# A change to a kernel

A Trainium2 kernel in Tile for eight cores. Each change is traced through the code before it is run; then its result is given, and at the end why.

## The reference

~~~python
import numpy as np
import jax
import jax.numpy as jnp
def _softmax(x, axis=-1):
    return jax.nn.softmax(x, axis=axis)
def _gelu(x):
    return jax.nn.gelu(x, approximate=True)
def _silu(x):
    return jax.nn.silu(x)
def _sigmoid(x):
    return jax.nn.sigmoid(x)
def _layernorm(x, axis=-1, eps=1e-05):
    m = jnp.mean(x, axis=axis, keepdims=True)
    v = jnp.var(x, axis=axis, keepdims=True)
    return (x - m) / jnp.sqrt(v + eps)
def _scatter_add(tgt, idx, src, axis=0):
    return tgt.at[idx].add(src)
def _segment_sum(src, seg, n):
    return jax.ops.segment_sum(src, seg, n)
kernel_name = 'mk_recurrent_d1_jaxref_r8_442af5'
def setup_float32(seed: int=0):
    np.random.seed(seed)
    _w = jnp.asarray
    def _L0_attn_setup():
        import jax, jax.numpy as jnp
        import numpy as np
        B, T, D = (1, 256, 512)
        H, G = (32, 8)
        HD = D // H
        REP = H // G
        KV_DIM = 2 * HD * G
        key = jax.random.key(0)
        k0, k1, k2, k3 = jax.random.split(key, 4)
        x = jax.random.normal(k0, (B, T, D), dtype=jnp.float32)
        Wq = jax.random.normal(k1, (D, D), dtype=jnp.float32) * 0.02
        Wkv = jax.random.normal(k2, (D, KV_DIM), dtype=jnp.float32) * 0.02
        Wo = jax.random.normal(k3, (D, D), dtype=jnp.float32) * 0.02
        bo = jnp.zeros((D,), dtype=jnp.float32)
        return {'x': x, 'Wq': Wq, 'Wkv': Wkv, 'Wo': Wo, 'bo': bo}
    _L0_attn_in = _L0_attn_setup()
    def _L0_ffn_setup():
        import jax, jax.numpy as jnp
        import numpy as np
        D_MODEL = 512
        D_HIDDEN = 1376
        RANK = 16
        BATCH, SEQ = (2, 256)
        def _matmul_lora(x, w, a, b, scale=1.0):
            out = jnp.einsum('bsd,hd->bsh', x, w)
            out = out + jnp.einsum('bsr,hr->bsh', jnp.einsum('bsd,rd->bsr', x, a), b) * scale
            return out
        key = jax.random.key(0)
        ks = jax.random.split(key, 10)
        s = 0.02
        return {'x': jax.random.normal(ks[0], (BATCH, SEQ, D_MODEL), jnp.float32), 'gate_w': jax.random.normal(ks[1], (D_HIDDEN, D_MODEL), jnp.float32) * s, 'up_w': jax.random.normal(ks[2], (D_HIDDEN, D_MODEL), jnp.float32) * s, 'down_w': jax.random.normal(ks[3], (D_MODEL, D_HIDDEN), jnp.float32) * s, 'gate_a': jax.random.normal(ks[4], (RANK, D_MODEL), jnp.float32) * s, 'gate_b': jax.random.normal(ks[5], (D_HIDDEN, RANK), jnp.float32) * s, 'up_a': jax.random.normal(ks[6], (RANK, D_MODEL), jnp.float32) * s, 'up_b': jax.random.normal(ks[7], (D_HIDDEN, RANK), jnp.float32) * s, 'down_a': jax.random.normal(ks[8], (RANK, D_HIDDEN), jnp.float32) * s, 'down_b': jax.random.normal(ks[9], (D_MODEL, RANK), jnp.float32) * s}
    _L0_ffn_in = _L0_ffn_setup()
    _d = {'L0_attn_x': _L0_attn_in['x'], 'L0_attn_Wq': _L0_attn_in['Wq'], 'L0_attn_Wkv': _L0_attn_in['Wkv'], 'L0_attn_Wo': _L0_attn_in['Wo'], 'L0_attn_bo': _L0_attn_in['bo'], 'L0_ffn_gate_w': _L0_ffn_in['gate_w'], 'L0_ffn_up_w': _L0_ffn_in['up_w'], 'L0_ffn_down_w': _L0_ffn_in['down_w'], 'L0_ffn_gate_a': _L0_ffn_in['gate_a'], 'L0_ffn_gate_b': _L0_ffn_in['gate_b'], 'L0_ffn_up_a': _L0_ffn_in['up_a'], 'L0_ffn_up_b': _L0_ffn_in['up_b'], 'L0_ffn_down_a': _L0_ffn_in['down_a'], 'L0_ffn_down_b': _L0_ffn_in['down_b']}
    _x0 = _d['L0_attn_x']
    _d['L0_attn_x'] = jax.random.normal(jax.random.fold_in(jax.random.key(0), 1), (2, 1024, 512), dtype=_x0.dtype)
    del _x0
    return _d
def reference_float32(L0_attn_x, L0_attn_Wq, L0_attn_Wkv, L0_attn_Wo, L0_attn_bo, L0_ffn_gate_w, L0_ffn_up_w, L0_ffn_down_w, L0_ffn_gate_a, L0_ffn_gate_b, L0_ffn_up_a, L0_ffn_up_b, L0_ffn_down_a, L0_ffn_down_b):
    def _L0_attn_ref(x, Wq, Wkv, Wo, bo):
        import jax, jax.numpy as jnp
        import numpy as np
        B, T, D = (1, 256, 512)
        H, G = (32, 8)
        HD = D // H
        REP = H // G
        KV_DIM = 2 * HD * G
        b, t, d = x.shape
        q = jnp.dot(x, Wq).reshape(b, t, H, HD).transpose(0, 2, 1, 3)
        kv = jnp.dot(x, Wkv).reshape(b, t, G, 2, HD).transpose(2, 3, 0, 1, 4)
        k, v = (kv[:, 0], kv[:, 1])
        k = jnp.broadcast_to(k[:, :, None], (G, b, REP, t, HD)).reshape(b, H, t, HD)
        v = jnp.broadcast_to(v[:, :, None], (G, b, REP, t, HD)).reshape(b, H, t, HD)
        scores = jnp.einsum('bhqd,bhkd->bhqk', q, k)
        causal = jnp.triu(jnp.ones((t, t), dtype=bool), 1)
        scores = jnp.where(causal[None, None], -jnp.inf, scores)
        weights = jax.nn.softmax(scores * (1.0 / HD ** 0.5), axis=-1)
        ctx = jnp.einsum('bhqk,bhkd->bhqd', weights, v)
        ctx = ctx.transpose(0, 2, 1, 3).reshape(b, t, d)
        return jnp.dot(ctx, Wo) + bo
    def _L0_ffn_ref(x, gate_w, up_w, down_w, gate_a, gate_b, up_a, up_b, down_a, down_b):
        import jax, jax.numpy as jnp
        import numpy as np
        D_MODEL = 512
        D_HIDDEN = 1376
        RANK = 16
        BATCH, SEQ = (2, 256)
        def _matmul_lora(x, w, a, b, scale=1.0):
            out = jnp.einsum('bsd,hd->bsh', x, w)
            out = out + jnp.einsum('bsr,hr->bsh', jnp.einsum('bsd,rd->bsr', x, a), b) * scale
            return out
        gate = _matmul_lora(x, gate_w, gate_a, gate_b)
        up = _matmul_lora(x, up_w, up_a, up_b)
        hidden = jax.nn.silu(gate) * up
        out = _matmul_lora(hidden, down_w, down_a, down_b)
        return out
    x = L0_attn_x
    xn = _layernorm(x, axis=-1)
    s = _L0_attn_ref(xn, L0_attn_Wq, L0_attn_Wkv, L0_attn_Wo, L0_attn_bo)
    g = _silu(_L0_ffn_ref(xn, L0_ffn_gate_w, L0_ffn_up_w, L0_ffn_down_w, L0_ffn_gate_a, L0_ffn_gate_b, L0_ffn_up_a, L0_ffn_up_b, L0_ffn_down_a, L0_ffn_down_b))
    x = x + s * g
    return x
_drawn_inputs = setup_float32
def setup_float32(seed=0):
    import zlib
    import numpy as np
    out = dict(_drawn_inputs(seed))
    spreads = {'L0_attn_bo': (0.0, 0.8)}
    factors = {'L0_attn_Wq': 8.0,
     'L0_attn_Wkv': 8.0,
     'L0_attn_Wo': 8.0,
     'L0_ffn_gate_w': 8.0,
     'L0_ffn_up_w': 8.0,
     'L0_ffn_down_w': 8.0,
     'L0_ffn_gate_a': 8.0,
     'L0_ffn_gate_b': 8.0,
     'L0_ffn_up_a': 8.0,
     'L0_ffn_up_b': 8.0,
     'L0_ffn_down_a': 8.0,
     'L0_ffn_down_b': 8.0}
    for name, (base, spread) in spreads.items():
        noise = np.random.default_rng([zlib.crc32(name.encode()), seed]).standard_normal(out[name].shape)
        drawn = base * np.exp(spread * noise) if base else spread * noise
        out[name] = jnp.asarray(drawn.astype(out[name].dtype))
    for name, factor in factors.items():
        out[name] = (out[name] * factor).astype(out[name].dtype)
    return out
def setup_inputs():
    return {k: jnp.asarray(v).astype(jnp.bfloat16) for k, v in setup_float32(0).items()}
def reference(**inputs):
    out = reference_float32(**{k: v.astype(jnp.float32) for k, v in inputs.items()})
    return jax.tree.map(lambda v: v.astype(jnp.bfloat16), out)
~~~

## The kernel

This version passes the check below.

~~~python
import concourse.bass as bass
import concourse.tile as tile
from concourse import mybir
BF = mybir.dt.bfloat16
F16 = mybir.dt.float16
F32 = mybir.dt.float32
ALU = mybir.AluOpType
ACTF = mybir.ActivationFunctionType
PSUM = bass.MemoryType.PSUM
D = 512
HID = 1376
SH = HID // 8
RANK = 16
NT = 11
SBW = 2 * 4 * SH + NT * 64
SHIFT = 320.0
EPS = 1e-5
GROUPS = [list(range(8))]
def input_shard_spec():
    return {}
def hw(t):
    return 128 if t < 10 else HID - 1280
def kernel(tc: tile.TileContext, ins: dict, outs: list) -> None:
    nc = tc.nc
    ins = {k: v[:] for k, v in ins.items()}
    x = ins["L0_attn_x"]
    out = outs[0][:]
    pid = nc.partition_id()
    c = pid % 4
    b = pid // 4
    with (
        tc.tile_pool(name="const", bufs=1) as cp,
        tc.tile_pool(name="work", bufs=2) as wp,
        tc.tile_pool(name="pp", bufs=6) as pp,
        tc.tile_pool(name="ps_s", bufs=2, space=PSUM) as ps_s,
        tc.tile_pool(name="ps_a", bufs=2, space=PSUM) as ps_a,
        tc.tile_pool(name="ps_m", bufs=2, space=PSUM) as ps_m,
        tc.manual_schedule(),
    ):
        ve, ac, gp, pe = nc.vector, nc.scalar, nc.gpsimd, nc.tensor
        xown = cp.tile([128, 2, 512], BF, name="xown")
        xv = x.rearrange("b (t i f) d -> b f i t d", t=2, i=128, f=4)
        nc.sync.dma_start(out=xown[:, 0, :], in_=xv[bass.ds(b, 1), bass.ds(c, 1), :, 0, :])
        ac.dma_start(out=xown[:, 1, :], in_=xv[bass.ds(b, 1), bass.ds(c, 1), :, 1, :])
        wkv = cp.tile([128, 4, 256], BF, name="wkv")
        nc.sync.dma_start(out=wkv[:], in_=ins["L0_attn_Wkv"].rearrange("(k p) n -> p k n", p=128))
        wq = cp.tile([128, 4, 512], BF, name="wq")
        ac.dma_start(out=wq[:], in_=ins["L0_attn_Wq"].rearrange("(k p) n -> p k n", p=128))
        gw, ga, gb = {}, {}, {}
        for n in ("gate", "up"):
            gw[n] = cp.tile([86, 2, 512], BF, name=f"{n}w")
            ga[n] = cp.tile([16, 512], BF, name=f"{n}a")
            gb[n] = cp.tile([86, 2, 16], BF, name=f"{n}b")
        dw = cp.tile([64, HID], BF, name="dw")
        da = cp.tile([16, HID], BF, name="da")
        db = cp.tile([64, 16], BF, name="db")
        wo = cp.tile([128, 8, 512], BF, name="wo")
        def fsl(n):
            return ins[n][bass.ds(pid * SH, SH), :].rearrange("(f p) d -> p f d", p=86)
        for n in ("gate", "up"):
            nc.sync.dma_start(out=gb[n][:], in_=fsl(f"L0_ffn_{n}_b"))
            ac.dma_start(out=ga[n][:], in_=ins[f"L0_ffn_{n}_a"])
        nc.sync.dma_start(out=db[:], in_=ins["L0_ffn_down_b"][bass.ds(pid * 64, 64), :])
        for n in ("gate", "up"):
            nc.sync.dma_start(out=gw[n][:], in_=fsl(f"L0_ffn_{n}_w"))
        nc.sync.dma_start(out=dw[:], in_=ins["L0_ffn_down_w"][bass.ds(pid * 64, 64), :])
        nc.sync.dma_start(out=da[:], in_=ins["L0_ffn_down_a"])
        ones_f = cp.tile([128, 128], F32, name="ones_f")
        ident_f = cp.tile([128, 128], F32, name="ident_f")
        id16 = cp.tile([128, 128], F16, name="id16")
        idb = cp.tile([128, 128], BF, name="idb")
        epst = cp.tile([128, 1], F32, name="epst")
        rowi = cp.tile([128, 1], F32, name="rowi")
        mrow = cp.tile([128, 4, 32], F32, name="mrow")
        ve.memset(ones_f[:], 1.0)
        ve.memset(epst[:], EPS)
        gp.affine_select(
            out=ident_f[:], in_=ones_f[:], pattern=[[-1, 128]], compare_op=ALU.is_equal,
            fill=0.0, base=0, channel_multiplier=1,
        )
        for g in range(4):
            gp.iota(
                rowi[32 * g : 32 * g + 32, :], pattern=[[0, 1]], base=0, channel_multiplier=1,
                allow_small_or_imprecise_dtypes=True,
            )
        for g in range(4):
            gp.iota(
                mrow[32 * g : 32 * g + 32, :, :], pattern=[[1, 4], [4, 32]], base=-g, channel_multiplier=-4,
                allow_small_or_imprecise_dtypes=True,
            )
        ve.memset(wo[:], 0.0)
        wkvv = wkv[:].rearrange("p k (h g a e) -> p k h g a e", h=2, g=4, a=2)
        wk2 = cp.tile([128, 4, 4, 2, 16], BF, name="wk2")
        wv2 = cp.tile([128, 4, 2, 4, 16], BF, name="wv2")
        wq2 = cp.tile([128, 4, 2, 4, 4, 2, 16], BF, name="wq2")
        wqv = wq[:].rearrange("p k (g h r e) -> p k h r g e", g=4, h=2, r=4)
        wqz = wq2[:].rearrange("p k h r g z e -> p (k h r g z e)")
        vaug = cp.tile([128, 2, 8, 4, 32], F16, name="vaug")
        vz = vaug[:].rearrange("p b j g e -> p (b j g) e")
        gp.memset(wqz[:, 0:2048], 0.0)
        gp.memset(wqz[:, 2048:4096], 0.0)
        tab = cp.tile([128, 2, 4], F32, name="tab")
        sel = cp.tile([128, 4], F32, name="sel")
        m4 = cp.tile([128, 4, 32], BF, name="m4")
        mask = cp.tile([128, 32], BF, name="mask")
        selv = cp.tile([128, 64], F16, name="selv")
        esel = cp.tile([128, 4, 32], F32, name="esel")
        own, nown, e16, qb = (sel[:, i : i + 1] for i in range(4))
        xnT = cp.tile([128, 4, 256], F16, name="xnT")
        kT = [[cp.tile([128, 4, 128], F16, name=f"kT{h}{q}") for q in range(2)] for h in range(2)]
        qT = [[cp.tile([128, 4, 128], F16, name=f"qT{h}{t}") for t in range(2)] for h in range(2)]
        stats = cp.tile([128, 2, 6], F32, name="stats")
        mv = cp.tile([128, 2, 2], F32, name="mv")
        sd = cp.tile([128, 2], F32, name="sd")
        rs = cp.tile([128, 2], F32, name="rs")
        kb = cp.tile([128, 2], F32, name="kb")
        kvs = cp.tile([128, 2, 8, 32], F16, name="kvs")
        kraw = cp.tile([128, 8, 8, 32], F16, name="kraw")
        vraw = cp.tile([128, 8, 8, 32], F16, name="vraw")
        def place_wq(h):
            for rep in range(4):
                ve.tensor_copy(wq2[:, :, h, rep, :, bass.ds(b, 1), :].squeeze(3), wqv[:, :, h, rep])
        ve.tensor_copy(id16[:], ident_f[:])
        ve.tensor_copy(selv[:], id16[:, bass.ds(b * 64, 64)])
        for t in range(2):
            ve.bn_stats(stats[:, t, :], xown[:, t, :])
            ve.bn_aggr(mv[:, t, :], stats[:, t, :])
            ac.activation(sd[:, t : t + 1], mv[:, t, 1:2], ACTF.Sqrt, bias=epst[:])
        warm = cp.tile([128, 1], F32, name="warm")
        ac.activation(warm[:], sd[:, 1:2], ACTF.Exp, scale=-1.0)
        xns = []
        for t in range(2):
            ve.reciprocal(rs[:, t : t + 1], sd[:, t : t + 1])
            xn = wp.tile([128, 512], F16, name="xn")
            ve.tensor_scalar(
                xn[:], xown[:, t, :], mv[:, t, 0:1], rs[:, t : t + 1], op0=ALU.subtract, op1=ALU.mult
            )
            xns.append(xn)
        for h in range(2):
            ve.tensor_copy(wk2[:, :, :, h, :], wkvv[:, :, h, :, 0, :])
        pts = []
        for t in range(2):
            pt = ps_m.tile([128, 4, 128], F16, name="mt", tag="m")
            for k in range(4):
                pe.transpose(pt[:, k, :], xns[t][:, k * 128 : k * 128 + 128], id16[:])
            pts.append(pt)
        ve.tensor_copy(xnT[:, :, 0:128], pts[0][:])
        ac.copy(xnT[:, :, 128:256], pts[1][:])
        for h in range(2):
            ve.tensor_copy(wv2[:, :, h, :, :], wkvv[:, :, h, :, 1, :])
        place_wq(0)
        kf = kvs[:].rearrange("p a j s -> p a (j s)")
        pk = []
        for a, w in enumerate((wk2, wv2)):
            p_ = ps_m.tile([128, 256], F32, name="mk", tag="m")
            for k in range(4):
                pe.matmul(
                    p_[:], w[:, k].rearrange("p a b e -> p (a b e)"), xnT[:, k, :], start=k == 0, stop=k == 3,
                )
            pk.append(p_)
        ve.tensor_copy(kf[:, 0, :], pk[0][:])
        ac.copy(kf[:, 1, :], pk[1][:])
        with tc.collective(replica_groups=GROUPS, shared_outs=[kraw[:], vraw[:]], sems=2) as cc:
            for a, dst in enumerate((kraw, vraw)):
                inc = cc.remote_dma_broadcast_einops(
                    dst[:], kvs[:, a], remote_sem=cc.sems[a], repeat="R p j s -> S p j R s"
                )
                cc.wait_inc(cc.sems[a], inc, acquire=[dst[:]])
        ve.tensor_scalar(tab[:, 0, 0:1], rowi[:], 16.0, None, op0=ALU.is_lt)
        ve.tensor_scalar(tab[:, 1, 0:1], rowi[:], 16.0, None, op0=ALU.is_ge)
        ve.tensor_scalar(tab[:, 0, 2:3], rowi[:], 16.0, None, op0=ALU.is_equal)
        ve.tensor_scalar(tab[:, 1, 2:3], rowi[:], 0.0, None, op0=ALU.is_equal)
        ve.tensor_scalar(tab[:, :, 1:2], tab[:, :, 0:1], -1.0, None, op0=ALU.mult)
        ve.tensor_scalar(tab[:, :, 3:4], tab[:, :, 2:3], -SHIFT, None, op0=ALU.mult)
        ve.tensor_copy(sel[:].unsqueeze(1), tab[:, bass.ds(b, 1), :])
        def q_mm(h, t):
            pq = ps_m.tile([128, 4, 128], F32, name="mq", tag="m")
            for rep in range(4):
                for k in range(4):
                    pe.matmul(
                        pq[:, rep, :], wq2[:, k, h, rep].rearrange("p g z e -> p (g z e)"),
                        xnT[:, k, 128 * t : 128 * t + 128], start=k == 0, stop=k == 3,
                    )
                if rep == 1:
                    yield
            if t == 0:
                ac.activation(qT[h][t][:], pq[:], ACTF.Identity, bias=qb)
            else:
                ve.tensor_scalar(qT[h][t][:], pq[:], qb, None, op0=ALU.add)
            yield
        def k_recv(h, q):
            if q == 0:
                ve.tensor_scalar(
                    kb[:, h : h + 1], kraw[:, 0, 4 * h, 0:1], nown, e16, op0=ALU.mult, op1=ALU.add
                )
            ve.tensor_scalar(
                kT[h][q][:].rearrange("p j (c s) -> p j c s", c=4),
                kraw[:, 4 * q : 4 * q + 4, 4 * h : 4 * h + 4, :], own, kb[:, h : h + 1], op0=ALU.mult, op1=ALU.add,
            )
        def v_recv(h, q):
            pv = ps_m.tile([128, 4, 64], F32, name="mvv", tag="m")
            for jj in range(4):
                pe.matmul(
                    pv[:, jj, :], vraw[:, 4 * q + jj, 4 * h : 4 * h + 4, :].rearrange("p c s -> p (c s)"),
                    selv[:], start=True, stop=True,
                )
            ve.tensor_copy(vaug[:, h, 4 * q : 4 * q + 4, :, 0:16], pv[:].rearrange("p j (g e) -> p j g e", g=4))
        send = cp.tile([128, SBW], BF, name="send")
        wgu = cp.tile([128, 8, 8, SH], BF, name="wgu")
        wdn = cp.tile([128, 8, NT, 64], BF, name="wdn")
        wguf = wgu[:].rearrange("p a r s -> p a (r s)")
        bT = cp.tile([16, 2 * SH + 64], BF, name="bT")
        def prep_bt():
            pb = ps_m.tile([16, 2 * SH + 64], BF, name="mb", tag="m")
            for a, n in enumerate(("gate", "up")):
                for f in range(2):
                    pe.transpose(
                        pb[:, a * SH + f * 86 : a * SH + f * 86 + 86], gb[n][:, f, :], idb[0:86, 0:86]
                    )
            pe.transpose(pb[:, 2 * SH : 2 * SH + 64], db[:], idb[0:64, 0:64])
            ve.tensor_copy(bT[:], pb[:])
        def prep_gu(a, n, k2):
            pw = ps_m.tile([128, 2, SH], F32, name="mw", tag="m")
            for kk in range(2):
                k = 2 * k2 + kk
                for f in range(2):
                    o = pw[:, kk, f * 86 : f * 86 + 86]
                    pe.matmul(o, gw[n][:, f, k * 128 : k * 128 + 128], idb[0:86, 0:86], start=True, stop=False)
                    pe.matmul(
                        o, ga[n][:, k * 128 : k * 128 + 128],
                        bT[:, a * SH + f * 86 : a * SH + f * 86 + 86], start=False, stop=True,
                    )
            o0 = a * 4 * SH + k2 * 2 * SH
            ve.tensor_copy(send[:, o0 : o0 + 2 * SH], pw[:].rearrange("p k s -> p (k s)"))
        def prep_dn(t0, t1):
            pd = ps_m.tile([128, 8, 64], F32, name="md", tag="m")
            for t in range(t0, t1):
                m = hw(t)
                o = pd[0:m, t - t0, :]
                pe.matmul(o, dw[:, 128 * t : 128 * t + m], idb[0:64, 0:64], start=True, stop=False)
                pe.matmul(o, da[:, 128 * t : 128 * t + m], bT[:, 2 * SH :], start=False, stop=True)
            o0 = 8 * SH + t0 * 64
            nfull = min(t1, 10) - t0
            ve.tensor_scalar(
                send[:, o0 : o0 + 64 * nfull], pd[:, 0:nfull, :].rearrange("p t d -> p (t d)"), 0.5, None, op0=ALU.mult
            )
            if t1 == 11:
                ve.tensor_scalar(
                    send[0:96, SBW - 64 : SBW], pd[0:96, 2, :], 0.5, None, op0=ALU.mult
                )
        def gather_w(which):
            dst = (wgu, wdn)[which]
            with tc.collective(replica_groups=GROUPS, shared_outs=[dst[:]], sems=1) as cc:
                (recv,) = cc.sems
                if which == 0:
                    inc = cc.remote_dma_broadcast_einops(
                        wgu[:], send[:, 0 : 8 * SH].rearrange("p (a s) -> p a s", a=8),
                        remote_sem=recv, repeat="R p a s -> S p a R s",
                    )
                else:
                    inc = cc.remote_dma_broadcast_einops(
                        wdn[:], send[:, 8 * SH :].rearrange("p (t d) -> p t d", d=64),
                        remote_sem=recv, repeat="R p t d -> S p R t d",
                    )
                cc.wait_inc(recv, inc, acquire=[dst[:]])
        hid = cp.tile([128, NT + 1, 256], BF, name="hid")
        g2 = cp.tile([128, 2, 512], F32, name="g2")
        ctxT = [cp.tile([128, 8, 128], BF, name=f"ctx{t}") for t in range(2)]
        def ffn_up():
            prev = None
            def post(t, pg):
                m = hw(t)
                th = wp.tile([128, 256], F32, name="th")
                ac.activation(th[0:m], pg[0:m, 0, :], ACTF.Tanh, scale=0.5)
                sl = wp.tile([128, 256], F32, name="sl")
                ve.scalar_tensor_tensor(sl[0:m], th[0:m], 1.0, pg[0:m, 0, :], op0=ALU.add, op1=ALU.mult)
                ve.tensor_tensor(hid[0:m, t, :], sl[0:m], pg[0:m, 1, :], op=ALU.mult)
            for t in range(NT):
                m = hw(t)
                pg = ps_m.tile([128, 2, 256], F32, name="mg", tag="m")
                for a in range(2):
                    for k in range(4):
                        pe.matmul(
                            pg[0:m, a, :],
                            wguf[:, 4 * a + k, 128 * t : 128 * t + m], xnT[:, k, :], start=k == 0, stop=k == 3,
                        )
                    if a == 0:
                        if prev is not None:
                            post(*prev)
                        yield
                prev = (t, pg)
                yield
            post(*prev)
            yield
        def ffn_down(t):
            pf = ps_m.tile([128, 512], F32, name="mf", tag="m")
            for u in range(NT):
                m = hw(u)
                pe.matmul(
                    pf[:].rearrange("p (r d) -> p r d", r=8),
                    hid[0:m, u, t * 128 : t * 128 + 128],
                    wdn[0:m, :, u, :],
                    start=u == 0, stop=u == NT - 1,
                )
                if u % 3 == 2:
                    yield
            yield
            th = wp.tile([128, 512], F32, name="th2")
            ac.activation(th[:], pf[:], ACTF.Tanh, scale=0.5)
            ve.scalar_tensor_tensor(g2[:, t, :], th[:], 1.0, pf[:], op0=ALU.add, op1=ALU.mult)
            yield
        every = [cp.tile([128, 8, 512], BF, name=f"every{t}") for t in range(2)]
        def finish(t):
            po = ps_m.tile([128, 512], F32, name="mo", tag="m")
            for u in range(8):
                pe.matmul(po[:], ctxT[t][:, u, :], wo[:, u, :], start=u == 0, stop=u == 7)
                if u % 3 == 2:
                    yield
            y = wp.tile([128, 512], F32, name="y")
            ve.scalar_tensor_tensor(y[:], po[:], 0.5, g2[:, t, :], op0=ALU.mult, op1=ALU.mult)
            yo = wp.tile([128, 512], BF, name="yo")
            ve.tensor_tensor(yo[:], y[:], xown[:, t, :], op=ALU.add)
            with tc.collective(replica_groups=GROUPS, shared_outs=[every[t][:]], sems=1) as cc:
                (recv,) = cc.sems
                inc = cc.remote_dma_broadcast_einops(every[t][:], yo[:], remote_sem=recv, repeat="R p f -> S p R f")
                cc.wait_inc(recv, inc, acquire=[every[t][:]])
            for bb in range(2):
                nc.sync.dma_start(
                    out=out[bb].rearrange("(t i c) d -> t i c d", t=2, i=128, c=4)[t],
                    in_=every[t][:, 4 * bb : 4 * bb + 4, :],
                )
            yield
        steps = [(t, h, j) for t in range(2) for h in range(2) for j in range(4 * (t + 1))]
        Os = {}
        def s_exp(s, pr):
            t, h, j = s
            i0 = max(0, 32 * j - 128 * t)
            n = 128 - i0
            S = ps_s.tile([128, 2, 512], F32, name="S")
            P = pp.tile([128, 2, 512], BF, name="P")
            for gi in range(2):
                g = 2 * pr + gi
                pe.matmul(
                    S[:, gi, 0 : 4 * n].rearrange("p (r n) -> p r n", r=4),
                    kT[h][j // 4][32 * g : 32 * g + 32, j % 4, :],
                    qT[h][t][32 * g : 32 * g + 32, :, i0:128],
                    start=True, stop=True,
                )
            ac.activation(P[:, :, 0 : 4 * n], S[:, :, 0 : 4 * n], ACTF.Exp, scale=0.25)
            if 32 * j >= 128 * t:
                dv = P[:, :, 0 : 4 * n].rearrange("p g (r n) -> p g r n", r=4)[:, :, :, 0:32]
                ve.tensor_tensor(
                    dv, dv, mask[:].unsqueeze(1).unsqueeze(1).to_broadcast([128, 2, 4, 32]), op=ALU.mult
                )
            return P
        def pv(s, Ps):
            t, h, j = s
            i0 = max(0, 32 * j - 128 * t)
            n = 128 - i0
            nj = 4 * (t + 1)
            if j == 0:
                Os[t, h] = ps_a.tile([128, 4, 128], F32, name="O")
            O = Os[t, h]
            for g in range(4):
                pe.matmul(
                    O[32 * g : 32 * g + 32, :, i0:128], vaug[:, h, j, g, :],
                    Ps[g // 2][:, g % 2, 0 : 4 * n].rearrange("p (r n) -> p r n", r=4),
                    start=j == 0, stop=j == nj - 1, tile_position=(0, 32 * g),
                )
        def norm(t, h):
            osb = wp.tile([128, 4, 128], F32, name="osb")
            ve.tensor_copy(osb[:], Os[t, h][:])
            lb = ps_m.tile([128, 4, 128], F32, name="lb", tag="m")
            pe.matmul(lb[:], esel[:].rearrange("p g e -> p (g e)"), osb[:], start=True, stop=True)
            R = wp.tile([128, 4, 128], F32, name="R")
            ve.reciprocal(R[:], lb[:])
            ve.tensor_tensor(ctxT[t][:, 4 * h : 4 * h + 4, :], osb[:], R[:], op=ALU.mult)
        def fill0():
            k_recv(1, 0)
            prep_bt()
            yield
            prep_gu(0, "gate", 0)
            yield
            v_recv(0, 0)
            prep_gu(0, "gate", 1)
            yield
            prep_gu(1, "up", 0)
            yield
            prep_gu(1, "up", 1)
            gather_w(0)
            yield
            yield from q_mm(1, 0)
            v_recv(1, 0)
            yield
            prep_dn(0, 8)
            yield
            prep_dn(8, 11)
            gather_w(1)
            yield
            yield from q_mm(0, 1)
            yield from q_mm(1, 1)
            k_recv(0, 1)
            v_recv(0, 1)
            yield
            k_recv(1, 1)
            v_recv(1, 1)
            yield
        def fill1():
            yield from ffn_up()
            yield from ffn_down(0)
            yield from finish(0)
            yield from ffn_down(1)
        def pull(f, n=1):
            for _ in range(n):
                if next(f, "end") == "end":
                    return
        ve.tensor_copy(idb[:], ident_f[:])
        ve.memset(send[96:128, SBW - 64 : SBW], 0.0)
        gp.memset(vz[:, :, 16:32], 0.0)
        gp.memset(vz[:, :, 16:17], 1.0)
        for g in range(4):
            nc.sync.dma_start(
                out=wo[32 * g : 32 * g + 16, :, :],
                in_=ins["L0_attn_Wo"].rearrange("(g u p) d -> g p u d", g=4, u=8, p=16)[g],
            )
        nc.sync.dma_start(out=wo[16:17, 0, :], in_=ins["L0_attn_bo"].unsqueeze(0))
        place_wq(1)
        for _ in q_mm(0, 0):
            pass
        ve.tensor_scalar(m4[:], mrow[:], 0.0, None, op0=ALU.is_ge)
        ve.tensor_copy(mask[:].unsqueeze(1), m4[:, bass.ds(c, 1), :])
        ve.tensor_copy(
            esel[:], ident_f[:].rearrange("p (g e) -> p g e", g=4)[:, :, 16:17].to_broadcast([128, 4, 32])
        )
        k_recv(0, 0)
        f0, f1 = fill0(), fill1()
        old = None
        for i, s in enumerate(steps):
            t = s[0]
            p0 = s_exp(s, 0)
            pull(f0, 2)
            if t == 1 and i >= 12:
                pull(f1, 2)
            p1 = s_exp(s, 1)
            if old is not None:
                pv(*old)
                if old[0][2] == 4 * old[0][0] + 3:
                    norm(*old[0][:2])
            if t == 1 and i >= 12:
                pull(f1)
            old = (s, (p0, p1))
        pv(*old)
        pull(f1, 100)
        norm(1, 1)
        for _ in finish(1):
            pass
~~~

## The check

Each version is built for the chip and then run in the instruction-level simulator with its race detector on. The run must end, and the outputs must be finite and agree with the reference within bounds. A version can fail by a data race, a semaphore race, a deadlock, NaN or inf, wrong values, a read of memory that it has not written, or a refusal by the build. The simulator fills memory that was never written with NaN and refuses most reads of bytes that still belong to an earlier tile. Tile gives a tile its slot at its first write; tiles of one tag take their slots in the order in which the code first writes them, while other ready work may be reordered; a deadlock over slots is found when the kernel is built.

## Change 1, to the kernel above

~~~diff
--- before.py
+++ after.py
@@ -45,30 +45,30 @@
         wkv = cp.tile([128, 4, 256], BF, name="wkv")
         nc.sync.dma_start(out=wkv[:], in_=ins["L0_attn_Wkv"].rearrange("(k p) n -> p k n", p=128))
         wq = cp.tile([128, 4, 512], BF, name="wq")
-        ac.dma_start(out=wq[:], in_=ins["L0_attn_Wq"].rearrange("(k p) n -> p k n", p=128))
-        gw, ga, gb = {}, {}, {}
-        for n in ("gate", "up"):
-            gw[n] = cp.tile([86, 2, 512], BF, name=f"{n}w")
-            ga[n] = cp.tile([16, 512], BF, name=f"{n}a")
-            gb[n] = cp.tile([86, 2, 16], BF, name=f"{n}b")
-        dw = cp.tile([64, HID], BF, name="dw")
-        da = cp.tile([16, HID], BF, name="da")
+        gub = cp.tile([86, 2, 2, 16], BF, name="gub")
+        gua = cp.tile([112, 2, 2, 512], BF, name="gua")
+        dwa = cp.tile([80, HID], BF, name="dwa")
         db = cp.tile([64, 16], BF, name="db")
-        wo = cp.tile([128, 8, 512], BF, name="wo")
+        ve.memset(gua[64:96, :, :, :], 0.0)
+        wo = cp.tile([128, 4, 512], BF, name="wo")
+        bo = cp.tile([1, 512], BF, name="bo")
         def fsl(n):
             return ins[n][bass.ds(pid * SH, SH), :].rearrange("(f p) d -> p f d", p=86)
-        for n in ("gate", "up"):
-            nc.sync.dma_start(out=gb[n][:], in_=fsl(f"L0_ffn_{n}_b"))
-            ac.dma_start(out=ga[n][:], in_=ins[f"L0_ffn_{n}_a"])
+        for a, n in enumerate(("gate", "up")):
+            nc.sync.dma_start(out=gub[:, a, :, :], in_=fsl(f"L0_ffn_{n}_b"))
+            nc.sync.dma_start(out=gua[0:86, a, :, :], in_=fsl(f"L0_ffn_{n}_w"))
+            nc.sync.dma_start(out=gua[96:112, a, :, :], in_=ins[f"L0_ffn_{n}_a"].unsqueeze(1).to_broadcast([16, 2, 512]))
+        nc.sync.dma_start(out=wq[:], in_=ins["L0_attn_Wq"].rearrange("(k p) n -> p k n", p=128))
         nc.sync.dma_start(out=db[:], in_=ins["L0_ffn_down_b"][bass.ds(pid * 64, 64), :])
-        for n in ("gate", "up"):
-            nc.sync.dma_start(out=gw[n][:], in_=fsl(f"L0_ffn_{n}_w"))
-        nc.sync.dma_start(out=dw[:], in_=ins["L0_ffn_down_w"][bass.ds(pid * 64, 64), :])
-        nc.sync.dma_start(out=da[:], in_=ins["L0_ffn_down_a"])
+        nc.sync.dma_start(out=dwa[0:64, :], in_=ins["L0_ffn_down_w"][bass.ds(pid * 64, 64), :])
+        nc.sync.dma_start(out=dwa[64:80, :], in_=ins["L0_ffn_down_a"])
         ones_f = cp.tile([128, 128], F32, name="ones_f")
         ident_f = cp.tile([128, 128], F32, name="ident_f")
         id16 = cp.tile([128, 128], F16, name="id16")
         idb = cp.tile([128, 128], BF, name="idb")
+        rgu = cp.tile([112, 2, 2, 86], BF, name="rgu")
+        rdn = cp.tile([80, 64], BF, name="rdn")
+        onesb = cp.tile([1, 128], BF, name="onesb")
         epst = cp.tile([128, 1], F32, name="epst")
         rowi = cp.tile([128, 1], F32, name="rowi")
         mrow = cp.tile([128, 4, 32], F32, name="mrow")
@@ -88,7 +88,7 @@
                 mrow[32 * g : 32 * g + 32, :, :], pattern=[[1, 4], [4, 32]], base=-g, channel_multiplier=-4,
                 allow_small_or_imprecise_dtypes=True,
             )
-        ve.memset(wo[:], 0.0)
+        ve.memset(rgu[64:96, :, :, :], 0.0)
         wkvv = wkv[:].rearrange("p k (h g a e) -> p k h g a e", h=2, g=4, a=2)
         wk2 = cp.tile([128, 4, 4, 2, 16], BF, name="wk2")
         wv2 = cp.tile([128, 4, 2, 4, 16], BF, name="wv2")
@@ -104,7 +104,6 @@
         m4 = cp.tile([128, 4, 32], BF, name="m4")
         mask = cp.tile([128, 32], BF, name="mask")
         selv = cp.tile([128, 64], F16, name="selv")
-        esel = cp.tile([128, 4, 32], F32, name="esel")
         own, nown, e16, qb = (sel[:, i : i + 1] for i in range(4))
         xnT = cp.tile([128, 4, 256], F16, name="xnT")
         kT = [[cp.tile([128, 4, 128], F16, name=f"kT{h}{q}") for q in range(2)] for h in range(2)]
@@ -120,7 +119,50 @@
         def place_wq(h):
             for rep in range(4):
                 ve.tensor_copy(wq2[:, :, h, rep, :, bass.ds(b, 1), :].squeeze(3), wqv[:, :, h, rep])
+        send = cp.tile([128, SBW], BF, name="send")
+        wgu = cp.tile([128, 8, 8, SH], BF, name="wgu")
+        wdn = cp.tile([128, 8, NT, 64], BF, name="wdn")
+        wguf = wgu[:].rearrange("p a r s -> p a (r s)")
+        def prep_bt():
+            pb = ps_m.tile([128, 4, 86], F32, name="mb", tag="m")
+            for a in range(2):
+                for f in range(2):
+                    pe.matmul(
+                        pb[96:112, 2 * a + f, :], gub[:, a, f, :], idb[0:86, 0:86], start=True, stop=True,
+                        tile_position=(0, 96),
+                    )
+            ac.copy(rgu[96:112].rearrange("p a f s -> p (a f) s"), pb[96:112])
+        def prep_bd():
+            pb = ps_m.tile([128, 64], F32, name="mbd", tag="m")
+            pe.matmul(pb[64:80], db[:], idb[0:64, 0:64], start=True, stop=True, tile_position=(0, 64))
+            ve.tensor_copy(rdn[64:80], pb[64:80])
+        def prep_gu(a, k2):
+            pw = ps_m.tile([128, 2, SH], F32, name="mw", tag="m")
+            for kk in range(2):
+                k = 2 * k2 + kk
+                for f in range(2):
+                    pe.matmul(
+                        pw[:, kk, f * 86 : f * 86 + 86], gua[:, a, f, k * 128 : k * 128 + 128], rgu[:, a, f, :],
+                        start=True, stop=True,
+                    )
+            o0 = a * 4 * SH + k2 * 2 * SH
+            ac.copy(send[:, o0 : o0 + 2 * SH], pw[:].rearrange("p k s -> p (k s)"))
+        def prep_dn(t0, t1):
+            pd = ps_m.tile([128, 8, 64], F32, name="md", tag="m")
+            for t in range(t0, t1):
+                m = hw(t)
+                pe.matmul(pd[0:m, t - t0, :], dwa[:, 128 * t : 128 * t + m], rdn[:], start=True, stop=True)
+            o0 = 8 * SH + t0 * 64
+            nfull = min(t1, 10) - t0
+            ve.tensor_scalar(
+                send[:, o0 : o0 + 64 * nfull], pd[:, 0:nfull, :].rearrange("p t d -> p (t d)"), 0.5, None, op0=ALU.mult
+            )
+            if t1 == 11:
+                ve.tensor_scalar(
+                    send[0:96, SBW - 64 : SBW], pd[0:96, 2, :], 0.5, None, op0=ALU.mult
+                )
         ve.tensor_copy(id16[:], ident_f[:])
+        ve.tensor_copy(idb[:], ident_f[:])
         ve.tensor_copy(selv[:], id16[:, bass.ds(b * 64, 64)])
         for t in range(2):
             ve.bn_stats(stats[:, t, :], xown[:, t, :])
@@ -148,6 +190,10 @@
         ac.copy(xnT[:, :, 128:256], pts[1][:])
         for h in range(2):
             ve.tensor_copy(wv2[:, :, h, :, :], wkvv[:, :, h, :, 1, :])
+        ve.tensor_copy(rgu[0:86].rearrange("p a f s -> p (a f) s"), idb[0:86, 0:86].unsqueeze(1).to_broadcast([86, 4, 86]))
+        ve.tensor_copy(rdn[0:64], idb[0:64, 0:64])
+        prep_bt()
+        prep_gu(0, 0)
         place_wq(0)
         kf = kvs[:].rearrange("p a j s -> p a (j s)")
         pk = []
@@ -205,49 +251,6 @@
                     selv[:], start=True, stop=True,
                 )
             ve.tensor_copy(vaug[:, h, 4 * q : 4 * q + 4, :, 0:16], pv[:].rearrange("p j (g e) -> p j g e", g=4))
-        send = cp.tile([128, SBW], BF, name="send")
-        wgu = cp.tile([128, 8, 8, SH], BF, name="wgu")
-        wdn = cp.tile([128, 8, NT, 64], BF, name="wdn")
-        wguf = wgu[:].rearrange("p a r s -> p a (r s)")
-        bT = cp.tile([16, 2 * SH + 64], BF, name="bT")
-        def prep_bt():
-            pb = ps_m.tile([16, 2 * SH + 64], BF, name="mb", tag="m")
-            for a, n in enumerate(("gate", "up")):
-                for f in range(2):
-                    pe.transpose(
-                        pb[:, a * SH + f * 86 : a * SH + f * 86 + 86], gb[n][:, f, :], idb[0:86, 0:86]
-                    )
-            pe.transpose(pb[:, 2 * SH : 2 * SH + 64], db[:], idb[0:64, 0:64])
-            ve.tensor_copy(bT[:], pb[:])
-        def prep_gu(a, n, k2):
-            pw = ps_m.tile([128, 2, SH], F32, name="mw", tag="m")
-            for kk in range(2):
-                k = 2 * k2 + kk
-                for f in range(2):
-                    o = pw[:, kk, f * 86 : f * 86 + 86]
-                    pe.matmul(o, gw[n][:, f, k * 128 : k * 128 + 128], idb[0:86, 0:86], start=True, stop=False)
-                    pe.matmul(
-                        o, ga[n][:, k * 128 : k * 128 + 128],
-                        bT[:, a * SH + f * 86 : a * SH + f * 86 + 86], start=False, stop=True,
-                    )
-            o0 = a * 4 * SH + k2 * 2 * SH
-            ve.tensor_copy(send[:, o0 : o0 + 2 * SH], pw[:].rearrange("p k s -> p (k s)"))
-        def prep_dn(t0, t1):
-            pd = ps_m.tile([128, 8, 64], F32, name="md", tag="m")
-            for t in range(t0, t1):
-                m = hw(t)
-                o = pd[0:m, t - t0, :]
-                pe.matmul(o, dw[:, 128 * t : 128 * t + m], idb[0:64, 0:64], start=True, stop=False)
-                pe.matmul(o, da[:, 128 * t : 128 * t + m], bT[:, 2 * SH :], start=False, stop=True)
-            o0 = 8 * SH + t0 * 64
-            nfull = min(t1, 10) - t0
-            ve.tensor_scalar(
-                send[:, o0 : o0 + 64 * nfull], pd[:, 0:nfull, :].rearrange("p t d -> p (t d)"), 0.5, None, op0=ALU.mult
-            )
-            if t1 == 11:
-                ve.tensor_scalar(
-                    send[0:96, SBW - 64 : SBW], pd[0:96, 2, :], 0.5, None, op0=ALU.mult
-                )
         def gather_w(which):
             dst = (wgu, wdn)[which]
             with tc.collective(replica_groups=GROUPS, shared_outs=[dst[:]], sems=1) as cc:
@@ -265,7 +268,7 @@
                 cc.wait_inc(recv, inc, acquire=[dst[:]])
         hid = cp.tile([128, NT + 1, 256], BF, name="hid")
         g2 = cp.tile([128, 2, 512], F32, name="g2")
-        ctxT = [cp.tile([128, 8, 128], BF, name=f"ctx{t}") for t in range(2)]
+        ctxT = [cp.tile([128, 4, 128], BF, name=f"ctx{t}") for t in range(2)]
         def ffn_up():
             prev = None
             def post(t, pg):
@@ -312,9 +315,10 @@
         every = [cp.tile([128, 8, 512], BF, name=f"every{t}") for t in range(2)]
         def finish(t):
             po = ps_m.tile([128, 512], F32, name="mo", tag="m")
-            for u in range(8):
-                pe.matmul(po[:], ctxT[t][:, u, :], wo[:, u, :], start=u == 0, stop=u == 7)
-                if u % 3 == 2:
+            pe.matmul(po[:], onesb[:], bo[:], start=True, stop=False)
+            for u in range(4):
+                pe.matmul(po[:], ctxT[t][:, u, :], wo[:, u, :], start=False, stop=u == 3)
+                if u == 1:
                     yield
             y = wp.tile([128, 512], F32, name="y")
             ve.scalar_tensor_tensor(y[:], po[:], 0.5, g2[:, t, :], op0=ALU.mult, op1=ALU.mult)
@@ -347,12 +351,17 @@
                     start=True, stop=True,
                 )
             ac.activation(P[:, :, 0 : 4 * n], S[:, :, 0 : 4 * n], ACTF.Exp, scale=0.25)
+            return P
+        def masks(s, Ps):
+            t, h, j = s
+            i0 = max(0, 32 * j - 128 * t)
+            n = 128 - i0
             if 32 * j >= 128 * t:
-                dv = P[:, :, 0 : 4 * n].rearrange("p g (r n) -> p g r n", r=4)[:, :, :, 0:32]
-                ve.tensor_tensor(
-                    dv, dv, mask[:].unsqueeze(1).unsqueeze(1).to_broadcast([128, 2, 4, 32]), op=ALU.mult
-                )
-            return P
+                for P in Ps:
+                    dv = P[:, :, 0 : 4 * n].rearrange("p g (r n) -> p g r n", r=4)[:, :, :, 0:32]
+                    ve.tensor_tensor(
+                        dv, dv, mask[:].unsqueeze(1).unsqueeze(1).to_broadcast([128, 2, 4, 32]), op=ALU.mult
+                    )
         def pv(s, Ps):
             t, h, j = s
             i0 = max(0, 32 * j - 128 * t)
@@ -368,29 +377,35 @@
                     start=j == 0, stop=j == nj - 1, tile_position=(0, 32 * g),
                 )
         def norm(t, h):
-            osb = wp.tile([128, 4, 128], F32, name="osb")
+            osb = wp.tile([128, 4, 128], BF, name="osb")
             ve.tensor_copy(osb[:], Os[t, h][:])
-            lb = ps_m.tile([128, 4, 128], F32, name="lb", tag="m")
-            pe.matmul(lb[:], esel[:].rearrange("p g e -> p (g e)"), osb[:], start=True, stop=True)
-            R = wp.tile([128, 4, 128], F32, name="R")
-            ve.reciprocal(R[:], lb[:])
-            ve.tensor_tensor(ctxT[t][:, 4 * h : 4 * h + 4, :], osb[:], R[:], op=ALU.mult)
+            pt = ps_m.tile([128, 4, 128], BF, name="pt", tag="m")
+            for r in range(4):
+                pe.transpose(pt[:, r, :], osb[:, r, :], idb[:])
+            R = wp.tile([128, 4, 4], F32, name="R")
+            ptv = pt[:].rearrange("p r (g e) -> p r g e", g=4)
+            ve.reciprocal(R[:], ptv[:, :, :, 16])
+            cq = wp.tile([128, 4, 4, 16], BF, name="cq")
+            ve.tensor_tensor(
+                cq[:].rearrange("p g r e -> p r g e"), ptv[:, :, :, 0:16],
+                R[:].unsqueeze(3).to_broadcast([128, 4, 4, 16]), op=ALU.mult,
+            )
+            yield
+            pc = ps_m.tile([128, 2, 128], BF, name="pc", tag="m")
+            for u in range(2):
+                pe.transpose(pc[:, u, :], cq[:, 2 * u : 2 * u + 2].rearrange("p g r e -> p (g r e)"), idb[:])
+            ve.tensor_copy(ctxT[t][:, 2 * h : 2 * h + 2, :], pc[:])
+            yield
         def fill0():
+            prep_gu(1, 1)
+            gather_w(0)
+            yield
             k_recv(1, 0)
-            prep_bt()
-            yield
-            prep_gu(0, "gate", 0)
-            yield
             v_recv(0, 0)
-            prep_gu(0, "gate", 1)
-            yield
-            prep_gu(1, "up", 0)
-            yield
-            prep_gu(1, "up", 1)
-            gather_w(0)
             yield
             yield from q_mm(1, 0)
             v_recv(1, 0)
+            prep_bd()
             yield
             prep_dn(0, 8)
             yield
@@ -414,43 +429,53 @@
             for _ in range(n):
                 if next(f, "end") == "end":
                     return
-        ve.tensor_copy(idb[:], ident_f[:])
         ve.memset(send[96:128, SBW - 64 : SBW], 0.0)
         gp.memset(vz[:, :, 16:32], 0.0)
         gp.memset(vz[:, :, 16:17], 1.0)
-        for g in range(4):
-            nc.sync.dma_start(
-                out=wo[32 * g : 32 * g + 16, :, :],
-                in_=ins["L0_attn_Wo"].rearrange("(g u p) d -> g p u d", g=4, u=8, p=16)[g],
-            )
-        nc.sync.dma_start(out=wo[16:17, 0, :], in_=ins["L0_attn_bo"].unsqueeze(0))
-        place_wq(1)
+        for gl in range(2):
+            for h in range(2):
+                nc.sync.dma_start(
+                    out=wo[64 * gl : 64 * gl + 64, 2 * h : 2 * h + 2, :],
+                    in_=ins["L0_attn_Wo"].rearrange("(gp gl h p) d -> gl h p gp d", gp=2, gl=2, h=2, p=64)[gl, h],
+                )
+        nc.sync.dma_start(out=bo[:], in_=ins["L0_attn_bo"].unsqueeze(0))
+        ve.memset(onesb[:], 1.0)
+        prep_gu(0, 1)
         for _ in q_mm(0, 0):
             pass
+        prep_gu(1, 0)
         ve.tensor_scalar(m4[:], mrow[:], 0.0, None, op0=ALU.is_ge)
         ve.tensor_copy(mask[:].unsqueeze(1), m4[:, bass.ds(c, 1), :])
-        ve.tensor_copy(
-            esel[:], ident_f[:].rearrange("p (g e) -> p g e", g=4)[:, :, 16:17].to_broadcast([128, 4, 32])
-        )
         k_recv(0, 0)
+        place_wq(1)
         f0, f1 = fill0(), fill1()
+        nf = []
+        def pull(n=1):
+            for _ in range(n):
+                for f in (f0, f1) if step >= 11 else (f0,):
+                    if next(f, "end") != "end":
+                        break
         old = None
-        for i, s in enumerate(steps):
-            t = s[0]
-            p0 = s_exp(s, 0)
-            pull(f0, 2)
-            if t == 1 and i >= 12:
-                pull(f1, 2)
-            p1 = s_exp(s, 1)
+        for step, st in enumerate(steps):
+            p0 = s_exp(st, 0)
+            if nf:
+                if next(nf[0], "end") == "end":
+                    nf.pop()
+            else:
+                pull()
+            if old is not None:
+                masks(*old)
+            p1 = s_exp(st, 1)
             if old is not None:
                 pv(*old)
                 if old[0][2] == 4 * old[0][0] + 3:
-                    norm(*old[0][:2])
-            if t == 1 and i >= 12:
-                pull(f1)
-            old = (s, (p0, p1))
+                    nf.append(norm(*old[0][:2]))
+            pull()
+            old = (st, (p0, p1))
+        masks(*old)
         pv(*old)
-        pull(f1, 100)
-        norm(1, 1)
+        pull(100)
+        for _ in norm(1, 1):
+            pass
         for _ in finish(1):
             pass
~~~

### Trace

1. Hunks in order.
 - Loads: `gw/ga/gb/dw/da` become `gub`, `gua` [112,2,2,512] and `dwa` [80,HID]. `wq` moves to the sync queue, `wo` shrinks to [128,4,512], and `bo` is new.
 - Constants: `rgu`, `rdn` and `onesb` are added. The `wo` memset becomes an `rgu[64:96]` memset, and `esel` goes.
 - `send/wgu/wdn` and the prep functions move up. `prep_bt` and `prep_bd` write PSUM partitions 96:112 and 64:80. `prep_gu` and `prep_dn` use one matmul each.
 - `idb` is filled earlier, and `prep_bt` and `prep_gu(0, 0)` run before the K/V projection.
 - `ctxT` is [128,4,128]. `finish` adds a `bo` matmul.
 - Masks leave `s_exp` for `masks`.
 - `norm` becomes a generator using transposes (tag "m" tiles `pt` and `pc`).
 - `fill0` is shortened, `wo` loads are re-laid, and `pull` and the main loop are rewritten.

2. Are all 112 rows of `gua` and `rgu` defined? `ve.memset(gua[64:96, :, :, :], 0.0)` precedes the DMA to `gua[0:86, ...]`, so rows 64–85 are overwritten and 86–95 stay zero. Rows 96–111 come from the broadcast A factor. For `rgu`, the memset of 64:96 precedes the identity copy to `rgu[0:86]` on the same engine, and `ac.copy(rgu[96:112]...)` fills the last 16. Overlapping writes belong to the same tiles, so Tile tracks them. Rows 86–95 give 0·0, not NaN. `dwa` is covered by 0:64 and 64:80; `rdn` by the identity in 0:64 and `prep_bd` in 64:80.

3. Is the folded arithmetic right? `prep_bt` uses stationary `gub[:, a, f, :]` [86,16] and moving identity [86,86], giving Bᵀ [16,86]. In `prep_gu`, stationary [112,128] and moving [112,86] give, at (d,s), W[s,d] + Σ A[r,d]·B[s,r]. That equals the two removed matmuls. `prep_bd` gives [16,64], and `prep_dn` likewise gives down-W plus the low-rank term. Each group is now a single start/stop matmul on its own columns, so no open accumulation can be cleared by another.

4. Are the partition-offset outputs legal? The output at 96 pairs with `tile_position=(0, 96)`, and the one at 64 with `(0, 64)`. The Trainium skill on TensorE says that the output's start partition picks the column tile and the operands' start picks the row tile. Operands start at 0, so both agree. `mb` holds 4·86·4 = 1376 bytes, `mw` also 1376, and `md` 2048, each within one bank. The copies start at partitions 96 and 64 on both sides, and the engines are ACT and DVE, both able to read PSUM.

5. Is every piece of `send` written before `gather_w(0)`? The calls are `prep_gu(0, 0)` early, `prep_gu(0, 1)` and `prep_gu(1, 0)` around `q_mm(0, 0)`, then `prep_gu(1, 1)` immediately before the gather. Offsets are 0, 344, 688 and 1032, each 344 wide, ending at 1376 = 8·SH. For the second gather, `prep_dn(0, 8)` writes 512 columns and `prep_dn(8, 11)` 128 plus rows 0:96 of the last 64; rows 96:128 come from the retained memset, issued before `fill0` runs. `idb` is copied before its first readers, and `ident_f` precedes it.

6. Does the head layout survive? Old ctx row order: g·128 + (4h+r)·16 + e. In `norm`, `pt[i, r, 32g+e]` holds the transposed O; column 16 of each g is the sum. `R` is indexed (r,g), and `cq` is stored (g,r,e). The transpose of `cq[:, 2u:2u+2]` places gl·64 + r·16 + e on partitions, in `ctxT` slot 2h+u. `wo[64*gl.., 2h+gp]` loads row gp·256 + gl·128 + h·64 + p. With g = 2gp+gl and p = 16r+e these match. The four DMAs cover all 128×4×512, so losing the memset leaves no hole. Unused rows 17–31 of each O block are zeros from `vz`, so the transpose meets no NaN.

7. Are `norm`'s operands legal? Transposes are BF16 in and BF16 out; each run is 128 even, aligned elements, as the Trainium skill on PSUM wants for 2-byte transposes. `reciprocal` reads one PSUM tensor; the multiply has one PSUM input and one SBUF input, `R`. bf16 reads begin at element-aligned offsets. The sum and numerator are rounded to bf16 before the division, an added relative error near 0.4%, of the order of `ctxT`'s own bf16 rounding.

8. Does `finish` still add the bias? `onesb` [1,128] against `bo` [1,512] starts the group, then four matmuls accumulate with `stop=u == 3`. The bias used to ride on row 16 through O·R = 1; it now enters once, directly.

9. Does `fill0` deliver in time with fewer pulls? Its yields: 1 gather, 2 `k_recv(1,0)`/`v_recv(0,0)`, 3–4 `q_mm(1,0)`, 5 `v_recv(1,0)`, 6–7 down prep, 8–9 `q_mm(0,1)`, 10–11 `q_mm(1,1)`, 12 and 13 the second-half receives. Step 0 takes yields 1 and 2; `pv(steps[0])` at step 1 has `vaug` for h=0. Step 1 takes 3, 4; step 2: 5, 6; step 3: 7, 8; step 4: 9, 10. `norm(0,0)` enters `nf` at step 4, so steps 5, 6 and 7 each give one pull: 11, 12, 13. Step 4 needs `kT[1][0]` and `qT[1][0]` (yields 2, 4): present. Step 8 needs `qT[0][1]` (9), step 12 `kT[0][1]` (12), and step 16 `qT[1][1]` (11): all present. `place_wq(1)` precedes the loop and hence `q_mm(1, 0)`.

10. Could `finish(0)` read `ctxT[0]` too soon? `norm(0,1)` joins at step 8 and runs its halves at 9 and 10, popping at 11. `f1` starts at step 11 only. `norm(1,0)` joins at 16 and ends its writes at 18. `pull(100)` covers what is left of about 35 yields, since `step` stays 23. `norm(1, 1)` precedes `finish(1)`.

11. Can PSUM slots deadlock? Tag "m" has two. `q_mm` holds one across a yield; `norm` then uses the other for `pt`, reads it in the same segment, and later `pc` likewise. `ffn_up` holds one tile at each yield; the previous tile's `post` is emitted before its mid yield. `f1` does not start until `f0` is exhausted. For O, two slots: tile (1,0) is first written at step 9, after (0,0) was copied at step 5. Tile (1,1) is first written at step 17, after (0,1) was copied at step 9.

12. Are masks applied before use? `masks(*old)` comes before `pv(*old)` in every iteration and after the loop. Its P tiles are at most four live of six. SBUF shrinks overall (`wo` loses 4096 bytes per partition, with `esel`, `osb` and `R` smaller too), so space closes.

13. Any wait cycle from earlier prep? PE now waits there on `gub`, `gua`, `idb` and `rgu`, all issued before the matmuls and none dependent on PE output except Bᵀ, whose ACT copy follows its own matmuls. The sync DMA to `gua[0:86, ...]` waits for data only on the first memset. The internals of `tc.collective` are not printed; call order remains K/V, gate/up, down, outputs.

14. No fault was found. The riskiest new access is `prep_gu`'s 112-row contraction over the gap 86–95, closed by the two 64:96 memsets placed before the 0:86 writes. Next is the re-laid head order, closed by step 6. The remaining doubts are bf16 tolerance and builder checks on narrow column tiles. The forecast is a pass.

Verdict before the run: it passes the check (chance of passing: 84 in 100).

### Result

The version passed the check.

## Why change 1 passed

A near version gave wrong values:

~~~text
AssertionError: relative error 4.597239e-01 > 2e-2
assert 0.45972393213151624 < 0.02
~~~

From that version to this one:

~~~diff
--- before.py
+++ after.py
@@ -50,4 +50,5 @@
         dwa = cp.tile([80, HID], BF, name="dwa")
         db = cp.tile([64, 16], BF, name="db")
+        ve.memset(gua[64:96, :, :, :], 0.0)
         wo = cp.tile([128, 4, 512], BF, name="wo")
         bo = cp.tile([1, 512], BF, name="bo")
@@ -88,5 +89,4 @@
                 allow_small_or_imprecise_dtypes=True,
             )
-        ve.memset(gua[64:96, :, :, :], 0.0)
         ve.memset(rgu[64:96, :, :, :], 0.0)
         wkvv = wkv[:].rearrange("p k (h g a e) -> p k h g a e", h=2, g=4, a=2)
~~~

The riskiest new operand is `gua`, whose 112 rows feed one contraction: W in 0:86, zeros in 86:96, the low-rank A in 96:112. `ve.memset(gua[64:96, :, :, :], 0.0)` overlaps W's rows 64 to 85. It is correct only because it stands before `nc.sync.dma_start(out=gua[0:86, a, :, :], ...)`. Tile orders the overlapping writes as the code does, so the DMA lands last and only the gap 86:96 stays zero, where `rgu[64:96]`'s memset also leaves zeros.

The near version has the same memset after the DMAs, beside the `rgu` one. It then wipes rows 64 to 85: 22 of 86 rows, in both halves and for both gate and up. That is 44 of each core's 172 hidden units, 352 of 1376, which lose their W term and keep only the A·B term. Nothing is unwritten or unordered, so no race or NaN arises; the message is `relative error 4.597239e-01 > 2e-2`. These moved lines are the only difference.

The rule comes from the code, with Tile's ordering of overlapping writes: the last write in code order stays. `rgu` obeys it too: its memset stands before the `idb` copy to `rgu[0:86]`. A chip given the near version's program would lose the same weights (not run).

The trace in hindsight. Step 2 decided it: it quoted the `gua` memset, placed it before the DMA to `gua[0:86, ...]` and kept rows 64–85; step 14 named the same access as the riskiest. The recount agrees: 13 yields in `fill0`, 35 in `fill1`, `send` offsets 0, 344, 688 and 1032. Step 13 rested on `tc.collective`, whose internals are not printed, and kept to call order. The result settles for this check the two doubts left open in step 14, the bf16 rounding in `norm` and the column tiles at 64 and 96; it settles neither for the chip.

To carry over. When weights are packed into one tile with a zeroed gap and the memset range overlaps a loaded range, check that the memset comes before the load in code order; ordered writes raise no race, only wrong values.
